# A change to a kernel

A Trainium2 kernel in Tile. Each change is traced through the code before it is run; then its result is given, and at the end why.

## The inputs

The reference program's inputs, by name, type and shape:

~~~text
x: float32 [16, 1024, 128]
adj: float32 [16, 1024, 1024]
nodemask: int32 [16, 1024]
L0_gnn_W_self_w: float32 [128, 128]
L0_gnn_W_self_b: float32 [128]
L0_gnn_W_nb_w: float32 [128, 128]
L0_gnn_W_nb_b: float32 [128]
L0_gnn_A1_w: float32 [256, 128]
L0_gnn_A1_b: float32 [128]
L0_gnn_A2_w: float32 [128, 1]
L0_gnn_A2_b: float32 [1]
L1_gnn_Wr1: float32 [128, 128]
L1_gnn_Wx1: float32 [128, 128]
L1_gnn_b1: float32 [128]
L1_gnn_g1: float32 [128]
L1_gnn_be1: float32 [128]
L1_gnn_Wr2: float32 [128, 128]
L1_gnn_Wx2: float32 [128, 128]
L1_gnn_b2: float32 [128]
L1_gnn_g2: float32 [128]
L1_gnn_be2: float32 [128]
L1_gnn_Wr3: float32 [128, 128]
L1_gnn_Wx3: float32 [128, 128]
L1_gnn_b3: float32 [128]
L1_gnn_g3: float32 [128]
L1_gnn_be3: float32 [128]
L1_gnn_Wl: float32 [384, 128]
L1_gnn_bl: float32 [128]
L2_gnn_W: float32 [128, 128]
L2_gnn_b: float32 [128]
L3_gnn_B: float32 [128, 128]
~~~

## The kernel

This version passes the check below. Parts that the changes do not touch are left out, as marked.

~~~python
from contextlib import ExitStack
import numpy as np
import concourse.bass as bass
import concourse.tile as tile
from concourse import mybir
from concourse._compat import with_exitstack
from concourse.masks import make_identity
F32 = mybir.dt.float32
F32R = mybir.dt.float32r
BF16 = mybir.dt.bfloat16
F16 = mybir.dt.float16
I32 = mybir.dt.int32
# ... lines 13 to 16 left out
PSUM = bass.MemoryType.PSUM
DRAM = bass.MemoryType.DRAM
B, N, F = 16, 1024, 128
P = 128
T = N // P
LN_EPS = 1e-5
# ... lines 23 to 30 left out
class Consts:
    pass
def load_consts(nc, cp, t):
    c = Consts()
# ... lines 35 to 37 left out
    nc.gpsimd.memset(c.eps, LN_EPS)
    c.mhalf = cp.tile([P, T], F32, name="mhalf")
    nc.gpsimd.memset(c.mhalf, -0.5)
    c.half = cp.tile([P, T], F32, name="half")
    nc.gpsimd.memset(c.half, 0.5)
    return c
def layernorm_tail(nc, small, c, z, mv, out):
    ve = small.tile([P, T], F32, name="ve")
    nc.gpsimd.tensor_tensor(ve, mv[:, :, 1], c.eps, ALU.add)
    rstd = small.tile([P, T], F32, name="rstd")
    nc.gpsimd.tensor_tensor(rstd, ve, c.mhalf, ALU.pow)
    for it in range(T):
        nc.vector.tensor_scalar(
            out[:, it, :], z[:, it, :], mv[:, it, 0:1], rstd[:, it : it + 1],
            op0=ALU.subtract, op1=ALU.mult,
        )
def row_stats(nc, small, z, mv, n=P):
    st = small.tile([P, 6], F32, name="st")
    nc.vector.bn_stats(st[:n], z)
    nc.vector.bn_aggr(mv, st[:n])
def load_mask(nc, cp, t):
    mask_i = cp.tile([P, B * T], I32, name="mask_i")
    nc.sync.dma_start(mask_i, t["mask_rows"])
    mf = cp.tile([P, B * T], F32, name="mf")
    nc.vector.tensor_copy(mf, mask_i)
    return mf
NG, W, C = 10, 104, 128
NP = NG * W
E = W + 1
LAST = N - (NG - 1) * W
BANDS = NG // 2
UNITS = NG + 1
CHUNKS = ((0, 4), (4, 8), (8, 11))
# ... lines 71 to 85 stand in the diff
    i = np.arange(P)
    same = i[:, None] == i[None, :]
    upper = i[:, None] < i[None, :]
    rank = np.zeros((P, E), np.float16)
    rank[:W, :W] = upper[:W, :W] + EDGE * same[:W, :W]
    rank[:W, W] = 1
    arrays["k_rank"] = rank
    offs = np.zeros((P, P), np.float16)
    offs[:W] = upper[:W]
    arrays["k_offs"] = offs
# ... lines 96 to 105 stand in the diff
    ep = ctx.enter_context(tc.tile_pool(name="t_e", bufs=1))
    cp = ctx.enter_context(tc.tile_pool(name="t_c", bufs=1))
    lp = ctx.enter_context(tc.tile_pool(name="t_l", bufs=2))
    sm = ctx.enter_context(tc.tile_pool(name="t_s", bufs=4))
    ps_w = ctx.enter_context(tc.tile_pool(name="t_pw", bufs=2, space=PSUM))
    ps_g = ctx.enter_context(tc.tile_pool(name="t_pg", bufs=3, space=PSUM))
    ps_a = ctx.enter_context(tc.tile_pool(name="t_pa", bufs=1, space=PSUM))
    def load(name, shape, dtype=F16):
        w = (cp if name == "k_id" else ep).tile(shape, dtype, name=name)
        nc.sync.dma_start(w, t[name])
        return w
    MT = [ep.tile([P, NG, (NG - 1) * W + P], F16, name=f"mask{i}") for i in range(2)]
    for m in MT:
        nc.gpsimd.memset(m[:W, :, N:], 0.0)
        nc.gpsimd.memset(m[64:W, NG - 1, :N], 0.0)
    QS = [ep.tile([P, UNITS, C], F16, name=f"qs{i}") for i in range(2)]
    for q in QS:
        nc.gpsimd.memset(q[:W, :, W:], 0.0)
# ... lines 124 to 137 stand in the diff
    k_id = load("k_id", [P, W])
    w_a2 = cp.tile([P, F], F32, name="w_a2")
    nc.sync.dma_start(w_a2, row_broadcast(t["L0_gnn_A2_w"], F))
    with tc.tile_pool(name="t_w", bufs=1) as wp:
        def weight(name, src, shape=[P, F]):
            w = wp.tile(shape, F32, name=name)
            nc.sync.dma_start(w, src)
            return w
        wsT = weight("wsT", t["wsT"])
        wnT = weight("wnT", t["wnT"])
        a1_i = weight("a1_i", t["L0_gnn_A1_w"][0:F, :])
        a1_j = weight("a1_j", t["L0_gnn_A1_w"][F : 2 * F, :])
        nc.sync.dma_start(w_all[:, :F], t["L0_gnn_W_nb_w"])
        nc.sync.dma_start(w_all[:, 3 * F :], t["L0_gnn_W_self_w"])
        pw = ps_w.tile([P, 512], F32, name="pw")
        nc.tensor.matmul(pw[:, :F], wsT, a1_i, start=True, stop=True)
        nc.tensor.matmul(pw[:, F : 2 * F], wnT, a1_j, start=True, stop=True)
        nc.scalar.copy(w_all[:, F : 3 * F], pw[:, : 2 * F])
# ... lines 156 to 158 left out
        nc.vector.tensor_copy(bs_all, bs.to_broadcast([P, P]))
        bn_all = wp.tile([P, P], F32, name="bn_all", tag="wnT")
        nc.vector.tensor_copy(bn_all, bn.to_broadcast([P, P]))
# ... lines 162 to 164 left out
        pw = ps_w.tile([P, 512], F32, name="pw")
        nc.tensor.matmul(pw[:, :F], bs_all, a1_i, start=True, stop=False)
        nc.tensor.matmul(pw[:, :F], bn_all, a1_j, start=False, stop=True)
        bias = wp.tile([P, 2, F], F32, name="bias")
        nc.vector.tensor_tensor(bias[:, 0, :], pw[:, :F], a1_b, ALU.add)
        nc.vector.tensor_tensor(bias[:, 1, :], row_s, row_n, ALU.add)
        rows = wp.tile([P, 2, F], F32, name="rows")
        part = wp.tile([P, 2, F], BF16, name="part")
        for k in range(3):
            nc.vector.tensor_copy(part, bias)
            nc.vector.tensor_tensor(bias, bias, part, ALU.subtract)
            if k == 0:
                nc.vector.tensor_scalar(rows, part, c.ident[:, 0:1], None, op0=ALU.mult)
            else:
                nc.vector.scalar_tensor_tensor(
                    rows, part, c.ident[:, k : k + 1], rows, op0=ALU.mult, op1=ALU.add
                )
        nc.vector.tensor_copy(bias3, rows)
    self_edge = cp.tile([P, B, NG], F32, name="self_edge")
    nc.sync.dma_start(self_edge, t["adj_diag"])
    nc.vector.tensor_scalar(self_edge, self_edge, 0.0, None, op0=ALU.is_gt)
    OWN = [ep.tile([P, NG, 2, F + 1], F32, name=f"own{i}") for i in range(2)]
    seen_one_way = cp.tile([P, B * BANDS, 2], F32, name="seen_one_way")
    seen_total = cp.tile([P, B], F32, name="seen_total")
    seen_score = cp.tile([P, B], F32, name="seen_score")
    seen_self = cp.tile([P, B * NG], F32, name="seen_self")
    seen_z = cp.tile([P, B * NG], F32, name="seen_z")
    for s in (seen_one_way, seen_total, seen_score, seen_self):
        nc.vector.memset(s, 0.0)
    nc.vector.memset(seen_z, 1.0)
    S = {}
    PA = [ps_a.tile([P, 512], F32, name=f"pa{k}") for k in range(3)]
    G3, OVER = 3 * (F + 1), 512 - 3 * (F + 1)
    def sums_of(s):
        if s < NG - 1:
# ... lines 200 to 519 stand in the diff
HALF = B // 2
def pattern_constants(arrays):
    i = np.arange(P)
    less = (i[:, None] < i[None, :]).astype(np.float16)
    same = (i[:, None] == i[None, :]).astype(np.float16)
    arrays["q_less"] = less
    arrays["q_slot"] = less - np.float16(1)
    arrays["q_same"] = same
    run = np.ones((P, N), np.float16)
    run[:, :P] = less + same * np.float16(1 + EDGE)
    arrays["q_run"] = run
    node = np.arange(1, N + 1).astype(np.float16)
    arrays["q_node"] = np.ascontiguousarray(np.broadcast_to(node.reshape(T, P).T[:, :, None], (P, T, P)))
    arrays["q_one_up"] = np.ascontiguousarray(np.broadcast_to(node[:P], (P, P)))
def rolling(tasks, most, lag):
    todo, active, ended = list(tasks), [], set()
    while todo or active:
        for task in list(todo):
            name, kind, steps, after = task
            same = [a for a in active if a[1] == kind]
            if len(same) < most[kind] and (not same or same[-1][3] >= lag) and ended.issuperset(after):
                active.append([name, kind, steps, 0])
                todo.remove(task)
        for a in list(active):
            try:
                next(a[2])
                a[3] += 1
            except StopIteration:
                active.remove(a)
                ended.add(a[0])
@with_exitstack
def phase_pattern(ctx, tc, t, c, mask_d, slots_d, x1_d, keep, flags):
# ... lines 552 to 555 left out
    wp = ctx.enter_context(tc.tile_pool(name="q_w", bufs=2))
    sm = ctx.enter_context(tc.tile_pool(name="q_s", bufs=4))
    lp = ctx.enter_context(tc.tile_pool(name="q_l", bufs=1))
    ps_s = ctx.enter_context(tc.tile_pool(name="q_ps", bufs=4, space=PSUM))
    ps_b = ctx.enter_context(tc.tile_pool(name="q_pb", bufs=2, space=PSUM))
    def load(name, shape, dtype=F16):
        w = kp.tile(shape, dtype, name=name)
        nc.sync.dma_start(w, t[name])
        return w
    less = load("q_less", [P, P])
    slot_m = load("q_slot", [P, P])
    same = load("q_same", [P, P])
    run = load("q_run", [P, N])
# ... lines 569 to 579 left out
    base = cp.tile([P, B, T, P], F16, name="base")
    RB = cp.tile([P, B, P], F16, name="rb")
    V = cp.tile([P, B, P], F32, name="v_all")
# ... lines 583 to 596 left out
    def slots(k, chosen, upto):
# ... lines 598 to 602 left out
        oh = wp.tile([P, T, P], F16, name="oh", bufs=3)
# ... lines 604 to 608 left out
    def nodes(k, oh, pc):
# ... lines 610 to 612 left out
        first = float(k % B * N)
# ... lines 614 to 616 left out
    def inner(k0, k1):
        k = slice(k0, k1)
        at = sm.tile([P, k1 - k0], F32, name="at")
# ... lines 620 to 629 left out
    def find(b):
# ... lines 631 to 659 left out
        for last in range(2):
# ... lines 661 to 671 left out
        oh = slots(b, cand, upto)
# ... lines 673 to 689 left out
        pg = ps_b.tile([P, T, P], F32, name="pg", tag="pb")
# ... lines 691 to 711 left out
        junk = sm.tile([P, P], BF16, name="junk_e", bufs=2)
        nc.vector.scalar_tensor_tensor(
            junk, pr[:, :P], num0[:, b : b + 1], half_same, op0=ALU.add, op1=ALU.mult,
            accum_out=early[:, b : b + 1],
# ... lines 716 to 719 left out
        pb = ps_b.tile([P, T, P], F32, name="pt", tag="pb")
# ... lines 721 to 736 left out
        def wide(name, dtype=F16):
# ... lines 738 to 767 left out
        nc.vector.scalar_tensor_tensor(up, rb, EDGE, rm, op0=ALU.is_ge, op1=ALU.is_gt)
        w1, w2 = tiny("w1"), tiny("w2")
        nc.vector.tensor_scalar(w1, h, EDGE, None, op0=ALU.add)
        nc.vector.scalar_tensor_tensor(w2, h, 2.0, big, op0=ALU.mult, op1=ALU.mult)
        nc.vector.tensor_scalar(w2, w2, EDGE, None, op0=ALU.add)
        py = ps_b.tile(shape, F32, name="py", tag="pb")
# ... lines 774 to 778 left out
        nc.vector.scalar_tensor_tensor(low, py, EDGE, y1, op0=ALU.is_ge, op1=ALU.mult)
# ... lines 780 to 789 left out
        own = wide("own")
# ... lines 791 to 804 left out
        pt = ps_b.tile(shape, F32, name="pt", tag="pb")
# ... lines 806 to 822 left out
        nc.scalar.activation(e1, pb, AF.Sign, bias=below[:, b : b + 1], scale=-1.0)
# ... lines 824 to 837 left out
        oh = slots(B + b, lone, upto)
# ... lines 839 to 873 left out
def phase_conv(ctx, tc, t, c, x1_d, x1T_d, slots_d, keep, uT_d):
    nc = tc.nc
    wp = ctx.enter_context(tc.tile_pool(name="b_w", bufs=2))
    cp = ctx.enter_context(tc.tile_pool(name="b_c", bufs=1))
    small = ctx.enter_context(tc.tile_pool(name="b_s", bufs=4))
    ps_q = ctx.enter_context(tc.tile_pool(name="b_pq", bufs=3, space=PSUM))
    ps_t = ctx.enter_context(tc.tile_pool(name="b_pt", bufs=2, space=PSUM))
    SETS = B + 4
    ORDER = [s for g in range(4) for s in (4 * g, 4 * g + 1, B + g, 4 * g + 2, 4 * g + 3)]
# ... lines 883 to 897 left out
        part = wp.tile([P, F], BF16, name="part", bufs=1)
# ... lines 899 to 912 left out
        shift = wp.tile([P, P], F32, name="shift", bufs=1)
        nc.vector.tensor_copy(shift, bn[:, 1:2].to_broadcast([P, P]))
        pt = ps_t.tile([P, 4, P], F32, name="pt")
# ... lines 916 to 918 left out
        pt = ps_t.tile([P, 4, P], F32, name="pt")
# ... lines 920 to 928 left out
    for layer in (1, 2, 3):
# ... lines 930 to 932 left out
        bias = wp.tile([P, F], F32, name="bias")
# ... lines 934 to 943 left out
        bias = spread(bias, "rows")
        if layer == 1:
            bias_u = bias
        H, Q, R, S, U = {}, {}, {}, {}, {}
# ... lines 948 to 963 left out
                    pt = ps_t.tile([P, 4, P], F32, name="pt")
# ... lines 965 to 969 left out
            pq = Q[i] = ps_q.tile([P, T, F], F32, name="pq")
# ... lines 971 to 980 left out
                    pt = ps_t.tile([P, 4, P], F32, name="pt")
# ... lines 982 to 1030 left out
                pt = ps_t.tile([P, 4, P], F32, name="pt")
# ... lines 1032 to 1053 left out
        mv = small.tile([P, 2], F32, name="mv")
# ... lines 1055 to 1064 left out
        sc = small.tile([P, 2], F32, name="sc")
# ... lines 1066 to 1090 left out
def phase_end(ctx, tc, t, c, x1_d, keep, uT_d, ys, out, flags):
# ... lines 1092 to 1094 left out
    wp = ctx.enter_context(tc.tile_pool(name="e_w", bufs=2))
    small = ctx.enter_context(tc.tile_pool(name="e_s", bufs=4))
    ps_p = ctx.enter_context(tc.tile_pool(name="e_pp", bufs=3, space=PSUM))
    ps_g = ctx.enter_context(tc.tile_pool(name="e_pg", bufs=3, space=PSUM))
    ps_t = ctx.enter_context(tc.tile_pool(name="e_pt", bufs=2, space=PSUM))
    S = {}
    def load(b):
        s = S[b] = Consts()
        s.x = wp.tile([P, T, F], F32, name="x", bufs=3)
        nc.sync.dma_start(s.x, x1_d[b].rearrange("(t p) f -> p t f", p=P))
        s.h = []
        for l in range(3):
            hT = wp.tile([P, N], F32, name=f"h{l}")
            nc.sync.dma_start(hT, uT_d[l][b])
            s.h.append(hT)
# ... lines 1110 to 1131 left out
            s.mv = small.tile([P, T, 2], F32, name="mv")
            s.rstd = small.tile([P, T], F32, name="rstd")
# ... lines 1134 to 1136 left out
        ve = small.tile([P, 4], F32, name="ve")
# ... lines 1138 to 1163 left out
            s.xT = wp.tile([P, N], F32, name="xT")
        pt = ps_t.tile([P, 4, P], F32, name="pt")
# ... lines 1166 to 1188 left out
        pg = ps_g.tile([P, F + 1], F32, name="pg")
# ... lines 1190 to 1197 left out
        pg = neighbours(b, it, vals[b % 2], F + 1)
# ... lines 1199 to 1217 left out
        pg = neighbours(b, it, s.v, F)
# ... lines 1219 to 1227 left out
            shift = small.tile([P, 4], F32, name="shift")
# ... lines 1229 to 1231 left out
    def store(b, half):
        s, y = S[b], ys[b % 2]
        for j in range(4):
            it = half * 4 + j
            nc.scalar.activation(
                y[:, it, :], s.x[:, it, :], AF.Identity, scale=s.rstd[:, it : it + 1],
                bias=s.shift[half][:, j : j + 1],
            )
        if half:
            nc.sync.dma_start(out[b].rearrange("(t p) f -> p t f", p=P), y)
    def negative(b, jt):
        junk = wp.tile([P, N], BF16, name="neg", bufs=1)
# ... lines 1244 to 1248 left out
    for half in range(2):
# ... lines 1250 to 1254 left out
    for half in range(2):
        turn(0, half)
    for half in range(2):
# ... lines 1258 to 1312 left out
    lp = ctx.enter_context(tc.tile_pool(name="a_l", bufs=2))
# ... lines 1314 to 1316 left out
    def load(name, src, shape):
        w = cp.tile(shape, F32, name=name)
        nc.sync.dma_start(w, src)
        return w
# ... lines 1321 to 1345 left out
        xT = lp.tile([P, N], F32, name="xT", bufs=1)
# ... lines 1347 to 1352 left out
        for w, bias, w2, bias2, to in (
            (w_self, b_self, a1_i, a1_b, d.aT), (w_nb, b_nb, a1_j, None, d.cT)
        ):
# ... lines 1356 to 1381 left out
        d.mv = lp.tile([P, T, 2], F32, name="mv_rows")
# ... lines 1383 to 1390 left out
        nc.vector.tensor_reduce(nmax, sc, AX.X, ALU.max, negate=True)
# ... lines 1392 to 1394 left out
        nc.scalar.activation(e, sc, AF.Exp, bias=nmax, accum_out=total)
# ... lines 1396 to 1399 left out
        for half in range(2):
# ... lines 1401 to 1425 left out
        xT1 = lp.tile([P, T, P], F32, name="x1T", tag="eT")
        for half in range(2):
# ... lines 1428 to 1433 left out
    for _ in prepare(0):
# ... lines 1435 to 1450 left out
            sc = ps_sc.tile([P, N], F32, name="sc")
# ... lines 1452 to 1473 left out
        for _ in g:
# ... lines 1475 to 1482 left out
    def load(name, src, shape):
        w = cp.tile(shape, F32, name=name)
        nc.sync.dma_start(w, src)
        return w
# ... lines 1487 to 1501 left out
    S = {}
    def build_rows(k, r0):
        if r0 == 0:
            S[k] = dp.tile([P, P, P], U8, name="S")
        ld = dp.tile([P, AC, P], F32, name="adj_seg")
# ... lines 1507 to 1514 left out
        ld = dp.tile([P, CH, P], U8, name="rt_seg")
# ... lines 1516 to 1539 left out
                    pt = ps_d.tile([P, 8, P], BF16, name="pt")
# ... lines 1541 to 1590 left out
    for _ in dilation():
# ... lines 1592 to 1600 left out
    ps_g = ctx.enter_context(tc.tile_pool(name="b_pg", bufs=4, space=PSUM))
# ... lines 1602 to 1614 left out
        bias = wp.tile([P, F], F32, name="bias")
# ... lines 1616 to 1619 left out
                pt = ps_t.tile([P, 4, P], F32, name="pt")
# ... lines 1621 to 1662 left out
                pg = ps_g.tile([P, F + 1], F32, name="pg")
# ... lines 1664 to 1675 left out
                junk = small.tile([P, F], F32, name="junk", bufs=2)
# ... lines 1677 to 1689 left out
        mv = small.tile([P, 2], F32, name="mv")
# ... lines 1691 to 1694 left out
        sc = small.tile([P, 2], F32, name="sc")
# ... lines 1696 to 1708 left out
    ps_g = ctx.enter_context(tc.tile_pool(name="c_pg", bufs=4, space=PSUM))
# ... lines 1710 to 1727 left out
        xT = wp.tile([P, N], F32, name="xT")
        for half in range(2):
            pt = ps_t.tile([P, 4, P], F32, name="pt")
# ... lines 1731 to 1734 left out
    S = {}
# ... lines 1736 to 1751 left out
        mv = small.tile([P, T, 2], F32, name="mv")
# ... lines 1753 to 1768 left out
        xT = turned(s.x)
# ... lines 1770 to 1775 left out
        mv = small.tile([P, T, 2], F32, name="mv")
        for it in range(T):
            pg = ps_g.tile([P, F + 1], F32, name="pg")
# ... lines 1779 to 1794 left out
        xT = turned(s.x)
# ... lines 1796 to 1800 left out
        mv = small.tile([P, T, 2], F32, name="mv")
        for it in range(T):
            pg = ps_g.tile([P, F + 1], F32, name="pg")
# ... lines 1804 to 1841 left out
    x1_d = [dram.tile([N, F], F32, name=f"x1_d{b}") for b in range(B)]
    x1T_d = dram.tile([B, F, N], F32, name="x1T_d")
    mask_d = dram.tile([B, N, N], F16, name="mask_d")
# ... lines 1845 to 1847 left out
    keep.index = cp.tile([P, 2 * B], I32, name="keep_index")
# ... lines 1849 to 1886 left out
    arrays = {k: np.ascontiguousarray(v) for k, v in inputs.items()}
# ... lines 1888 to 1918 left out
~~~

## The check

Each version is built for the chip and then run in the instruction-level simulator with its race detector on. The run must end, and the outputs must be finite and agree with the reference within bounds. A version can fail by a data race, a semaphore race, a deadlock, NaN or inf, wrong values, a read of memory that it has not written, or a refusal by the build. The simulator fills memory that was never written with NaN and refuses most reads of bytes that still belong to an earlier tile. Tile gives a tile its slot at its first write; tiles of one tag take their slots in the order in which the code first writes them, while other ready work may be reordered; a deadlock over slots is found when the kernel is built. The race detector takes semaphore waits and drains, with what follows from them, as order. Queue order serves between TensorE's matmuls and transposes, except in the row-tile case below; on another engine it does not order a compute instruction's write after an earlier compute instruction's read, whatever the distance. It also counts as data races, when nothing orders them, two engines on one PSUM bank and 32-partition quadrant, reads included; two matmuls from different row tiles of one tiling mode into one bank and quadrant; and two Pool instructions in which different Q7 cores both read or both write the same 16 partitions, the cores being counted from each operand's start partition. A wait on an engine's compute instruction covers its earlier compute instructions. Most reads of SBUF or PSUM bytes last written under another tensor's name are refused, padding included.

## Change 1, to the kernel above

~~~diff
--- before.py
+++ after.py
@@ -71,15 +71,6 @@
 EDGE = 256.0
 SCORE_MAX = 60.0
 FLAGS = 11
-def weave(*threads):
-    threads = [[g, n, 0] for g, n in threads if g is not None]
-    while threads:
-        t = min(threads, key=lambda x: x[2] / x[1])
-        try:
-            next(t[0])
-            t[2] += 1
-        except StopIteration:
-            threads.remove(t)
 def band(r):
     return [(i, j) for i in (r, NG - 1 - r) for j in range(i, NG)]
 def constants(arrays):
@@ -96,10 +87,20 @@
     step = (same.astype(np.float16) - (i[:, None] == i[None, :] + 1)).astype(np.float16)
     step[:, W:] = 0
     arrays["k_step"] = step
-    arrays["k_slot"] = np.ascontiguousarray(np.broadcast_to(i, (P, P)).astype(np.float16))
+    arrays["k_next"] = np.ascontiguousarray(np.broadcast_to(i + 1, (P, P)).astype(np.float16))
     arrays["k_slot_edge"] = np.ascontiguousarray(np.broadcast_to(i + EDGE, (P, P)).astype(np.float32))
     arrays["k_id"] = np.ascontiguousarray(np.broadcast_to(i[:W] + 1, (P, W)).astype(np.float16))
     arrays["k_id_col"] = (i[:, None] + 1).astype(np.float16)
+def as_traced(tc, first):
+    last = {}
+    for i in tc.nc.cur_bb.bb.instructions[first:]:
+        if i.engine in last:
+            tc.add_manual_dep(
+                i, last[i.engine].name,
+                mybir.DependencyInfo(mybir.DependencyClass.NoSync, mybir.DependencyReason.DATA),
+                reason="as_traced",
+            )
+        last[i.engine] = i
 @with_exitstack
 def phase_att(ctx, tc, t, c, x1_d, x1T_d, mask_d, flags):
     nc = tc.nc
@@ -124,14 +125,14 @@
     k_rank = load("k_rank", [P, E])
     k_offs = load("k_offs", [P, P])
     k_step = load("k_step", [P, P])
-    k_slot = load("k_slot", [P, C])
+    k_next = load("k_next", [P, C])
     k_slot_edge = load("k_slot_edge", [P, C], F32)
     k_id_col = load("k_id_col", [P, 1])
     w_all = ep.tile([P, 4 * F], F32, name="w_all")
     bias3 = ep.tile([P, 2, F], BF16, name="bias3")
     off_diag = ep.tile([P, W], F16, name="off_diag")
     nc.vector.tensor_scalar(off_diag, c.ident[:, :W], 0.0, None, op0=ALU.is_equal)
-    zeros = ep.tile([P, 512], BF16, name="zeros")
+    zeros = ep.tile([P, P], BF16, name="zeros")
     nc.vector.memset(zeros, 0.0)
     ones = ep.tile([P, W], BF16, name="ones_w")
     nc.vector.memset(ones, 1.0)
@@ -200,320 +201,442 @@
             return ((s // 3, s % 3 * (F + 1), slice(0, F + 1)),)
         return (0, G3, slice(0, OVER)), (1, G3, slice(OVER, F + 1))
     def clear(k):
-        nc.tensor.matmul(PA[k][:W], zeros[:, :W], zeros, start=True, stop=True, skip_group_check=True)
-    def masks(b):
-        mt = MT[b % 2]
-        engine, queue = (nc.gpsimd, nc.sync) if b else (nc.vector, nc.scalar)
-        for s in range(NG):
-            n = W if s < NG - 1 else LAST
-            ld = lp.tile([P, N], F32, name="ld")
-            queue.dma_start(ld[:n], t["adjT"][b, s * W : s * W + n, :])
-            engine.tensor_scalar(mt[:n, s, :N], ld[:n], 0.0, None, op0=ALU.is_gt)
-            d = mt[:n, s, s * W : (s + 1) * W]
-            engine.tensor_tensor(d, d, off_diag[:n], ALU.mult)
-            nc.sync.dma_start(mask_d[b, s * W : s * W + n, :], mt[:n, s, :N])
-            yield
-    def projections(b):
+        nc.tensor.matmul(
+            PA[k][:W].rearrange("p (a f) -> p a f", f=P), zeros[:, :W],
+            zeros.unsqueeze(1).to_broadcast([P, 4, P]), start=True, stop=True, skip_group_check=True,
+        )
+    def load_mask_rows(b, s):
+        n = W if s < NG - 1 else LAST
+        ld = lp.tile([P, N], F32, name="ld")
+        (nc.sync if b else nc.scalar).dma_start(ld[:n], t["adjT"][b, s * W : s * W + n, :])
+        return ld
+    def mask_rows(b, s, ld):
+        mt, n = MT[b % 2], W if s < NG - 1 else LAST
+        engine = nc.gpsimd if b else nc.vector
+        engine.tensor_scalar(mt[:n, s, :N], ld[:n], 0.0, None, op0=ALU.is_gt)
+        d = mt[:n, s, s * W : (s + 1) * W]
+        engine.tensor_tensor(d, d, off_diag[:n], ALU.mult)
+        return lambda: nc.sync.dma_start(mask_d[b, s * W : s * W + n, :], mt[:n, s, :N])
+    def begin(b):
         d = S[b] = Consts()
-        xT = lp.tile([P, NP], F32, name="xT", bufs=1)
-        nc.sync.dma_start(xT, t["xTp"][b])
+        d.xT = lp.tile([P, NP], F32, name="xT", bufs=1)
+        nc.sync.dma_start(d.xT, t["xTp"][b])
         d.parts = {}
         d.own = OWN[b % 2]
-        nc.gpsimd.memset(d.own[:W, :, 0, F : F + 1], 1.0)
         d.sc = lp.tile([P, BANDS * UNITS * 2], F32, name="sc")
-        nc.vector.memset(d.sc, 0.0)
+        nc.gpsimd.memset(d.sc, 0.0)
         d.off = lp.tile([P, BANDS * UNITS], F32, name="off")
-        nc.vector.memset(d.off, 0.0)
-        for s in (*range(4, NG), *range(4)):
-            pw = ps_w.tile([P, 512], F32, name="pw")
+        nc.gpsimd.memset(d.off, 0.0)
+    def projection(b, s):
+        d = S[b]
+        def products():
+            pw = d.pw = ps_w.tile([P, 512], F32, name="pw")
             nc.tensor.matmul(
-                pw[:W], xT[:, s * W : (s + 1) * W], w_all, start=True, stop=False, skip_group_check=True
+                pw[:W], d.xT[:, s * W : (s + 1) * W], w_all, start=True, stop=False, skip_group_check=True
             )
             nc.tensor.matmul(
                 pw[:W].rearrange("p (a f) -> p a f", f=F)[:, 1::2, :], ones, bias3, start=False, stop=True,
                 skip_group_check=True,
             )
+        def readers():
+            pw = d.pw
             hi = d.parts[s] = lp.tile([P, 2, 3 * F], F32R, name=f"parts{s}", bufs=1 if s < 4 else 2)
             z = sm.tile([P, F], F32, name="z_self", bufs=2)
             nc.scalar.copy(hi[:W, 0, :], pw[:W, : 3 * F])
+            nc.scalar.copy(z[:W], pw[:W, 2 * F : 3 * F])
             nc.scalar.copy(d.own[:W, s, :, :F], pw[:W].rearrange("p (a f) -> p a f", f=F)[:, ::3, :])
-            nc.scalar.copy(z[:W], pw[:W, 2 * F : 3 * F])
-            yield
             nc.vector.tensor_tensor(hi[:W, 1, :], pw[:W, : 3 * F], hi[:W, 0, :], ALU.subtract)
             nc.vector.tensor_tensor(z[:W], pw[:W, F : 2 * F], z[:W], ALU.add)
             k = b * NG + s
             nc.vector.scalar_tensor_tensor(
                 z[:W], z[:W], 0.0, w_a2[:W], op0=ALU.max, op1=ALU.mult, accum_out=seen_self[:W, k : k + 1]
             )
-            yield
+        return products, readers
+    def self_weight(b):
+        d = S[b]
         d.es = sm.tile([P, NG], F32, name="es", bufs=2)
-        k = slice(b * NG, (b + 1) * NG)
-        nc.scalar.activation(d.es[:W], seen_self[:W, k], AF.Exp)
-        yield
+        nc.scalar.activation(d.es[:W], seen_self[:W, b * NG : (b + 1) * NG], AF.Exp)
         nc.gpsimd.tensor_tensor(d.es[:W], d.es[:W], self_edge[:W, b, :], ALU.mult)
-        yield
-    OH = {}
-    def blocks(b, r):
-        d = S[b]
-        mt = MT[b % 2]
-        todo = band(r)
-        k = b * BANDS + r
-        pw = ps_w.tile([P, 512], F32, name="pw")
-        for n, (i, j) in enumerate(todo):
+    V = {}
+    def pieces():
+        return [(n0, min(4, UNITS - n0)) for n0 in range(0, UNITS, 4)]
+    def block(x):
+        if x not in V and x < B * BANDS:
+            v = V[x] = Consts()
+            v.x = x
+            b, v.r = divmod(x, BANDS)
+            v.d, v.mt, v.q, v.todo = S[b], MT[b % 2], QS[x % 2], band(v.r)
+        return V.get(x)
+    def counts(v, pw):
+        for n, (i, j) in enumerate(v.todo):
             nc.tensor.matmul(
-                pw[:, n : n + 1], mt[:W, j, i * W : i * W + P], k_rank[:W, W : W + 1], start=True, stop=True
+                pw[:, n : n + 1], v.mt[:W, j, i * W : i * W + P], k_rank[:W, W : W + 1], start=True, stop=True
             )
-        cnt = sm.tile([P, UNITS], F16, name="cnt", bufs=2)
-        nc.scalar.copy(cnt[:W], pw[:W, :UNITS])
-        yield
-        nc.tensor.matmul(pw[:, 16 : 16 + UNITS], k_offs[:W], cnt[:W], start=True, stop=True)
-        off = d.off[:E, r * UNITS : (r + 1) * UNITS]
-        nc.scalar.copy(off, pw[:E, 16 : 16 + UNITS])
-        yield
-        g = sm.tile([P, UNITS, C], F16, name="g", bufs=1)
+    def copy_counts(v, pw):
+        v.cnt = sm.tile([P, UNITS], F16, name="cnt", bufs=3)
+        nc.scalar.copy(v.cnt[:W], pw[:W, :UNITS])
+    def offsets(v, pw):
+        nc.tensor.matmul(pw[:, :UNITS], k_offs[:W], v.cnt[:W], start=True, stop=True)
+    def copy_offsets(v, pw):
+        v.off = v.d.off[:E, v.r * UNITS : (v.r + 1) * UNITS]
+        nc.scalar.copy(v.off, pw[:E, :UNITS])
+    def beyond(v, n0, m):
+        if n0 == 0:
+            v.g = sm.tile([P, UNITS, C], F16, name="g", bufs=1)
+        g = v.g[:E, n0 : n0 + m, :]
+        nc.gpsimd.tensor_tensor(
+            g, k_next[:E].unsqueeze(1).to_broadcast([E, m, C]),
+            v.off[:, n0 : n0 + m].unsqueeze(2).to_broadcast([E, m, C]), ALU.subtract,
+        )
+        nc.gpsimd.tensor_scalar(g, g, 1.0, 0.0, op0=ALU.min, op1=ALU.max)
+    def ranks(v, n0, m, pw):
+        pq = pw[:, : 4 * W].rearrange("p (n w) -> p n w", w=W)
+        nc.tensor.matmul(
+            pq[:, :m, :], k_offs[:W], v.cnt[:W, n0 : n0 + m].unsqueeze(2).to_broadcast([W, m, W]),
+            start=True, stop=False,
+        )
+        for n in range(m):
+            i, j = v.todo[n0 + n]
+            nc.tensor.matmul(
+                pq[:, n, :], v.mt[:W, j, i * W : i * W + P], k_rank[:W, :W], start=False, stop=n == m - 1
+            )
+    def copy_ranks(v, n0, m, pw):
+        pq = pw[:, : 4 * W].rearrange("p (n w) -> p n w", w=W)
+        nc.scalar.copy(v.q[:W, n0 : n0 + m, :W], pq[:W, :m, :])
+    def one_way(v, half):
+        i = (v.r, NG - 1 - v.r)[half]
+        at, nb = half * (NG - v.r), NG - i
+        junk = sm.tile([P, NG, W], BF16, name="one_way", bufs=1)
+        nc.vector.scalar_tensor_tensor(
+            junk[:W, :nb, :], v.q[:W, at : at + nb, :W], EDGE,
+            v.mt[:W, i, i * W : NP].rearrange("p (n w) -> p n w", w=W),
+            op0=ALU.is_ge, op1=ALU.not_equal, accum_out=seen_one_way[:W, v.x, half : half + 1],
+        )
+    def steps(v, n0, m, pw):
+        nc.tensor.matmul(
+            pw[:, : m * C].rearrange("p (n c) -> p n c", c=C), k_step[:E], v.g[:E, n0 : n0 + m, :],
+            start=True, stop=True,
+        )
+    def copy_steps(v, n0, m, pw):
+        if n0 == 0:
+            v.o = sm.tile([P, UNITS, 2, C], BF16, name="oh_b", bufs=1)
+        nc.scalar.copy(
+            v.o[:W, n0 : n0 + m, 0, :], pw[:W, : m * C].rearrange("p (n c) -> p n c", c=C)
+        )
+    def others(v, n0, m, pw):
+        for n in range(m):
+            nc.tensor.matmul(
+                pw[:, n * C : (n + 1) * C], v.q[:W, n0 + n, :], v.o[:W, n0 + n, 0, :], start=True, stop=True
+            )
+    def copy_others(v, n0, m, pw):
+        if n0 == 0:
+            v.ends = lp.tile([P, UNITS, 2, C], F32R, name="oh")
         nc.vector.tensor_tensor(
-            g[:E],
-            k_slot[:E].unsqueeze(1).to_broadcast([E, UNITS, C]),
-            off.unsqueeze(2).to_broadcast([E, UNITS, C]),
-            ALU.is_ge,
-        )
-        yield
-        q = QS[k % 2]
-        for n0 in range(0, UNITS, 4):
-            m = min(4, UNITS - n0)
-            pw = ps_w.tile([P, 512], F32, name="pw")
-            pq = pw[:, : 4 * W].rearrange("p (n w) -> p n w", w=W)
-            nc.tensor.matmul(
-                pq[:, :m, :], k_offs[:W], cnt[:W, n0 : n0 + m].unsqueeze(2).to_broadcast([W, m, W]),
-                start=True, stop=False,
-            )
-            for n in range(m):
-                i, j = todo[n0 + n]
-                nc.tensor.matmul(
-                    pq[:, n, :], mt[:W, j, i * W : i * W + P], k_rank[:W, :W], start=False, stop=n == m - 1
-                )
-            nc.scalar.copy(q[:W, n0 : n0 + m, :W], pq[:W, :m, :])
-            yield
-        at = 0
-        for half, i in enumerate((r, NG - 1 - r)):
-            nb = NG - i
-            junk = sm.tile([P, NG, W], BF16, name="one_way", bufs=1)
-            nc.vector.scalar_tensor_tensor(
-                junk[:W, :nb, :], q[:W, at : at + nb, :W], EDGE,
-                mt[:W, i, i * W : NP].rearrange("p (n w) -> p n w", w=W),
-                op0=ALU.is_ge, op1=ALU.not_equal, accum_out=seen_one_way[:W, k, half : half + 1],
-            )
-            at += nb
-            yield
-        o = sm.tile([P, UNITS, 2, C], BF16, name="oh_b", bufs=1)
-        wide = OH[b, r] = Consts()
-        wide.ends = lp.tile([P, UNITS, 2, C], F32R, name="oh")
-        for n0 in range(0, UNITS, 4):
-            m = min(4, UNITS - n0)
-            pw = ps_w.tile([P, 4, C], F32, name="pw")
-            nc.tensor.matmul(pw[:, :m, :], k_step[:E], g[:E, n0 : n0 + m, :], start=True, stop=True)
-            nc.scalar.copy(o[:W, n0 : n0 + m, 0, :], pw[:W, :m, :])
-            yield
-        for n0 in range(0, UNITS, 4):
-            m = min(4, UNITS - n0)
-            pw = ps_w.tile([P, 4, C], F32, name="pw")
-            for n in range(m):
-                nc.tensor.matmul(pw[:, n, :], q[:W, n0 + n, :], o[:W, n0 + n, 0, :], start=True, stop=True)
-            nc.vector.tensor_tensor(
-                o[:W, n0 : n0 + m, 1, :], pw[:W, :m, :],
-                k_slot_edge[:W].unsqueeze(1).to_broadcast([W, m, C]), ALU.is_equal,
-            )
-            nc.scalar.copy(wide.ends[:W, n0 : n0 + m], o[:W, n0 : n0 + m])
-            yield
-        pw = ps_w.tile([P, 512], F32, name="pw")
+            v.o[:W, n0 : n0 + m, 1, :], pw[:W, : m * C].rearrange("p (n c) -> p n c", c=C),
+            k_slot_edge[:W].unsqueeze(1).to_broadcast([W, m, C]), ALU.is_equal,
+        )
+    def widen(v, n0, m):
+        nc.scalar.copy(v.ends[:W, n0 : n0 + m], v.o[:W, n0 : n0 + m])
+    def numbers(v, pw):
         for n in range(UNITS):
             for e in range(2):
                 nc.tensor.matmul(
-                    pw[:, 2 * n + e : 2 * n + e + 1], o[:W, n, e, :], k_id_col[:W], start=True, stop=True
-                )
-            if n % 4 == 3:
-                yield
-        wide.ids = sm.tile([P, 2 * UNITS], F16, name="ids", bufs=3)
-        nc.scalar.copy(wide.ids, pw[:, : 2 * UNITS])
-        yield
+                    pw[:, 2 * n + e : 2 * n + e + 1], v.o[:W, n, e, :], k_id_col[:W], start=True, stop=True
+                )
+    def copy_numbers(v, pw):
+        v.ids = sm.tile([P, 2 * UNITS], F16, name="ids", bufs=3)
+        nc.scalar.copy(v.ids, pw[:, : 2 * UNITS])
+    def bank_job(*parts):
+        bank = []
+        def products():
+            bank.append(ps_w.tile([P, 512], F32, name="pw"))
+            for f, g, args, at in parts:
+                f(*args, bank[0][:, at:])
+        def readers():
+            for f, g, args, at in parts:
+                g(*args, bank[0][:, at:])
+        return products, readers
+    def block_job(x, s):
+        if s < 6:
+            v = block(x + 1)
+            f, g = ((steps, copy_steps), (others, copy_others))[s // 3]
+            return [bank_job((f, g, (v, *pieces()[s % 3]), 0))] if v else []
+        v, w, z = block(x + 2), block(x + 3), block(x + 1)
+        parts = []
+        if v:
+            parts.append((ranks, copy_ranks, (v, *pieces()[s - 8]), 0))
+        if s == 8 and w:
+            parts.append((counts, copy_counts, (w,), 4 * W))
+        if s == 10 and w:
+            parts.append((offsets, copy_offsets, (w,), 4 * W))
+        if s == 10 and z:
+            parts.append((numbers, copy_numbers, (z,), 4 * W + 16))
+        return [bank_job(*parts)] if parts else []
     def reversed_parts(x, step=1):
         return bass.AP(
             tensor=x.tensor, offset=x.offset + 2 * F, ap=[list(x.ap[0]), [-F * step, 4 - step], [1, F]]
         )
-    G = {}
-    def gather(b, r, lo, hi):
-        d = S[b]
-        wide = OH[b, r]
-        todo = band(r)
+    G, WE = {}, {}
+    def numbered(b, r, lo, hi):
         n = 2 * (hi - lo)
-        we = lp.tile([P, 8, W], F32, name="we")
+        we = WE[b, r, lo] = lp.tile([P, 8, W], F32, name="we")
         nc.vector.tensor_tensor(
             we[:, :n, :], k_id.unsqueeze(1).to_broadcast([P, n, W]),
-            wide.ids[:, 2 * lo : 2 * hi].unsqueeze(2).to_broadcast([P, n, W]), ALU.is_equal,
-        )
-        hg = lp.tile([P, 4, 2, F + 1], F32, name="hg", bufs=3)
-        G[b, r, lo] = we, hg
-        for u in range(lo, hi):
-            i, j = todo[u]
-            own, other = wide.ends[:W, u, 0, :], wide.ends[:W, u, 1, :]
-            pg = ps_g.tile([P, 4, F], F32, name="pg")
-            flat = pg.rearrange("p a f -> p (a f)")
-            ways = 2 if j > i else 1
-            first, step = (0, 1) if ways == 2 else (F, 2)
-            for p in range(2):
+            V[b * BANDS + r].ids[:, 2 * lo : 2 * hi].unsqueeze(2).to_broadcast([P, n, W]), ALU.is_equal,
+        )
+    def gather(b, r, u):
+        d, wide = S[b], V[b * BANDS + r]
+        i, j = band(r)[u]
+        own, other = wide.ends[:W, u, 0, :], wide.ends[:W, u, 1, :]
+        pg = ps_g.tile([P, 4, F], F32, name="pg")
+        flat = pg.rearrange("p a f -> p (a f)")
+        ways = 2 if j > i else 1
+        first, step = (0, 1) if ways == 2 else (F, 2)
+        for p in range(2):
+            nc.tensor.matmul(
+                flat[:, first : 3 * F], own, d.parts[i][:W, p, first:], start=p == 0, stop=False,
+                skip_group_check=True,
+            )
+        for p in range(2):
+            nc.tensor.matmul(
+                pg[:, 1::step, :], other, reversed_parts(d.parts[j][:W, p, :], step), start=False,
+                stop=p == 1, skip_group_check=True,
+            )
+        return pg, ways
+    def score(b, r, u, pg, ways):
+        d = S[b]
+        at = (r * UNITS + u) * 2
+        for e in range(ways):
+            junk = sm.tile([P, F], BF16, name="junk", bufs=2)
+            nc.vector.scalar_tensor_tensor(
+                junk, pg[:, 1 + e, :], 0.0, w_a2, op0=ALU.max, op1=ALU.mult,
+                accum_out=d.sc[:, at + e : at + e + 1],
+            )
+    def weigh(b, r, u, pg, ways):
+        d = S[b]
+        hg = G[b, r, u] = lp.tile([P, 2, F + 1], F32, name="hg", bufs=9)
+        at = (r * UNITS + u) * 2
+        nc.scalar.activation(hg[:, :ways, F], d.sc[:, at : at + ways], AF.Exp)
+        for e in range(ways):
+            nc.scalar.activation(hg[:, e, :F], pg[:, 3 - 3 * e, :], AF.Copy, scale=hg[:, e, F : F + 1])
+    def scatter(b, r, u):
+        hg, lo = G.pop((b, r, u)), min(u // 4, len(CHUNKS) - 1) * 4
+        we = WE[b, r, lo]
+        i, j = band(r)[u]
+        for e, s in enumerate((i, j)[: 2 if j > i else 1]):
+            for bank, at, part in sums_of(s):
                 nc.tensor.matmul(
-                    flat[:, first : 3 * F], own, d.parts[i][:W, p, first:], start=p == 0, stop=False,
-                    skip_group_check=True,
-                )
-            for p in range(2):
-                nc.tensor.matmul(
-                    pg[:, 1::step, :], other, reversed_parts(d.parts[j][:W, p, :], step), start=False,
-                    stop=p == 1, skip_group_check=True,
-                )
-            at = (r * UNITS + u) * 2
-            for e in range(ways):
-                junk = sm.tile([P, F], F32, name="junk", bufs=2)
-                nc.vector.scalar_tensor_tensor(
-                    junk, pg[:, 1 + e, :], 0.0, w_a2, op0=ALU.max, op1=ALU.mult,
-                    accum_out=d.sc[:, at + e : at + e + 1],
-                )
-            nc.scalar.activation(hg[:, u - lo, :ways, F], d.sc[:, at : at + ways], AF.Exp)
-            for e in range(ways):
-                nc.scalar.activation(
-                    hg[:, u - lo, e, :F], pg[:, 3 - 3 * e, :], AF.Copy, scale=hg[:, u - lo, e, F : F + 1]
-                )
-            yield
-    def scatter(b, r, lo, hi):
-        we, hg = G.pop((b, r, lo))
-        todo = band(r)
-        for u in range(lo, hi):
-            i, j = todo[u]
-            for e, s in enumerate((i, j)[: 2 if j > i else 1]):
-                for bank, at, part in sums_of(s):
-                    nc.tensor.matmul(
-                        PA[bank][:W, at : at + part.stop - part.start], we[:, 2 * (u - lo) + e, :],
-                        hg[:, u - lo, e, part], start=False, stop=True, skip_group_check=True,
+                    PA[bank][:W, at : at + part.stop - part.start], we[:, 2 * (u - lo) + e, :],
+                    hg[:, e, part], start=False, stop=True, skip_group_check=True,
+                )
+    def collect(b, k):
+        d = S[b]
+        for s in (*range(3 * k, 3 * k + 3), NG - 1):
+            for bank, at, part in sums_of(s):
+                if bank == k:
+                    nc.vector.scalar_tensor_tensor(
+                        d.own[:W, s, 0, part], d.own[:W, s, 0, part], d.es[:W, s : s + 1],
+                        PA[k][:W, at : at + part.stop - part.start], op0=ALU.mult, op1=ALU.add,
                     )
-            yield
-        if hi == UNITS:
-            OH.pop((b, r))
-    def collect(b):
+    def end_load(b):
         d = S[b]
         d.x = lp.tile([P, NG, F], F32, name="x_rows", bufs=1)
         nc.sync.dma_start(d.x[:W], t["xp"][b].rearrange("(s p) f -> p s f", p=W))
-        for k in range(3):
-            for s in (*range(3 * k, 3 * k + 3), NG - 1):
-                for bank, at, part in sums_of(s):
-                    if bank == k:
-                        nc.vector.scalar_tensor_tensor(
-                            d.own[:W, s, 0, part], d.own[:W, s, 0, part], d.es[:W, s : s + 1],
-                            PA[k][:W, at : at + part.stop - part.start], op0=ALU.mult, op1=ALU.add,
-                        )
-            if b + 1 < B:
-                clear(k)
-            yield
-    def finish(b):
-        d = S.pop(b)
-        x, h = d.x, d.own[:, :, 0, :]
-        k = slice(b * NG, (b + 1) * NG)
-        nc.vector.tensor_copy(seen_z[:W, k], h[:W, :, F])
-        rz = sm.tile([P, NG], F32, name="rz", bufs=2)
-        nc.vector.tensor_scalar(rz[:W], h[:W, :, F], 1e-20, None, op0=ALU.max)
-        nc.vector.reciprocal(rz[:W], rz[:W])
-        yield
-        mv = sm.tile([P, NG, 2], F32, name="mv", bufs=2)
-        rstd = sm.tile([P, NG], F32, name="rstd", bufs=2)
-        shift = sm.tile([P, NG], F32, name="shift", bufs=2)
-        for s in (*range(4, NG), *range(4)):
-            nc.vector.scalar_tensor_tensor(
-                h[:W, s, :F], h[:W, s, :F], rz[:W, s : s + 1], d.own[:W, s, 1, :F], op0=ALU.mult, op1=ALU.add
-            )
-            if s % 2:
-                yield
-            nc.vector.scalar_tensor_tensor(
-                x[:W, s, :], h[:W, s, :F], 0.0, x[:W, s, :], op0=ALU.max, op1=ALU.add
-            )
-            row_stats(nc, sm, x[:W, s, :], mv[:W, s, :], W)
-            yield
+    def end_seen(b):
+        d = S[b]
         nc.vector.tensor_reduce(seen_total[:, b : b + 1], d.off, AX.X, ALU.max)
         nc.vector.tensor_reduce(seen_score[:, b : b + 1], d.sc, AX.X, ALU.max)
+    def end_divide(b):
+        d = S[b]
+        h, k = d.own[:, :, 0, :], slice(b * NG, (b + 1) * NG)
+        d.rz = sm.tile([P, NG], F32, name="rz", bufs=2)
+        d.mv = sm.tile([P, NG, 2], F32, name="mv", bufs=2)
+        d.rstd = sm.tile([P, NG], F32, name="rstd", bufs=2)
+        d.shift = sm.tile([P, NG], F32, name="shift", bufs=2)
+        nc.vector.tensor_copy(seen_z[:W, k], h[:W, :, F])
+        nc.vector.tensor_scalar(d.rz[:W], h[:W, :, F], 1e-20, None, op0=ALU.max)
+        nc.vector.reciprocal(d.rz[:W], d.rz[:W])
+    def end_group(b, s):
+        d = S[b]
+        x, h = d.x[:W, s, :], d.own[:W, s, 0, :F]
+        nc.vector.scalar_tensor_tensor(
+            h, h, d.rz[:W, s : s + 1], d.own[:W, s, 1, :F], op0=ALU.mult, op1=ALU.add
+        )
+        nc.vector.scalar_tensor_tensor(x, h, 0.0, x, op0=ALU.max, op1=ALU.add)
+        row_stats(nc, sm, x, d.mv[:W, s, :], W)
+    def end_root(b, lo=0, hi=NG):
+        d, s = S[b], slice(lo, hi)
         ve = sm.tile([P, NG], F32, name="ve", bufs=2)
-        nc.gpsimd.tensor_scalar(ve[:W], mv[:W, :, 1], LN_EPS, None, op0=ALU.add)
-        nc.gpsimd.tensor_tensor(rstd[:W], ve[:W], c.mhalf[:W, 0:1].to_broadcast([W, NG]), ALU.pow)
-        nc.gpsimd.tensor_tensor(shift[:W], mv[:W, :, 0], rstd[:W], ALU.mult)
-        nc.gpsimd.tensor_scalar(shift[:W], shift[:W], -1.0, None, op0=ALU.mult)
-        for _ in range(8 if b + 1 < B else 0):
-            yield
-        for s in range(NG):
-            nc.scalar.activation(
-                x[:W, s, :], x[:W, s, :], AF.Identity, scale=rstd[:W, s : s + 1], bias=shift[:W, s : s + 1]
-            )
-            yield
-        m = (NG - 1) * W
-        nc.gpsimd.dma_start(x1_d[b][:m].rearrange("(s p) f -> p s f", p=W), x[:W, : NG - 1, :])
-        nc.gpsimd.dma_start(x1_d[b][m:], x[:LAST, NG - 1, :])
-        for s0 in range(0, NG, 4):
-            m = min(4, NG - s0)
-            pw = ps_w.tile([P, 512], F32, name="pw")
+        nc.gpsimd.tensor_scalar(ve[:W, s], d.mv[:W, s, 1], LN_EPS, None, op0=ALU.add)
+        nc.gpsimd.tensor_tensor(
+            d.rstd[:W, s], ve[:W, s], c.mhalf[:W, 0:1].to_broadcast([W, hi - lo]), ALU.pow
+        )
+        nc.gpsimd.tensor_tensor(d.shift[:W, s], d.mv[:W, s, 0], d.rstd[:W, s], ALU.mult)
+        nc.gpsimd.tensor_scalar(d.shift[:W, s], d.shift[:W, s], -1.0, None, op0=ALU.mult)
+    def end_norm(b, s):
+        d = S[b]
+        x = d.x[:W, s, :]
+        nc.scalar.activation(x, x, AF.Identity, scale=d.rstd[:W, s : s + 1], bias=d.shift[:W, s : s + 1])
+    def end_store(b):
+        x, m = S[b].x, (NG - 1) * W
+        nc.sync.dma_start(x1_d[b][:m].rearrange("(s p) f -> p s f", p=W), x[:W, : NG - 1, :])
+        nc.sync.dma_start(x1_d[b][m:], x[:LAST, NG - 1, :])
+    def end_turn(b, s0):
+        x, m = S[b].x, min(4, NG - s0)
+        d = Consts()
+        def products():
+            pw = d.pt = ps_w.tile([P, 512], F32, name="pw")
             for s in range(m):
                 nc.tensor.transpose(pw[:, s * W : (s + 1) * W], x[:W, s0 + s, :], c.ident[:W, :W])
-            x1T = lp.tile([P, 4 * W], F32, name="x1T")
-            nc.scalar.copy(x1T[:, : m * W], pw[:, : m * W])
+        def readers():
+            x1T = d.x1T = lp.tile([P, 4 * W], F32, name="x1T")
+            nc.scalar.copy(x1T[:, : m * W], d.pt[:, : m * W])
+        def store():
             n = min(N - s0 * W, m * W)
-            nc.gpsimd.dma_start(x1T_d[b][:, s0 * W : s0 * W + n], x1T[:, :n])
-            yield
-            yield
+            nc.sync.dma_start(x1T_d[b][:, s0 * W : s0 * W + n], d.x1T[:, :n])
+        return products, readers, store
     for k in range(3):
         clear(k)
-    weave((masks(0), 1), (projections(0), 2))
-    weave((blocks(0, 0), 1))
-    todo = [(b, r, *ch) for b in range(B) for r in range(BANDS) for ch in CHUNKS]
-    PER = BANDS * len(CHUNKS)
-    fin = nxt = None
-    for k, (b, r, lo, hi) in enumerate(todo):
-        at = k % PER
-        if at == 0 and b + 1 < B:
-            side, parts = masks(b + 1), projections(b + 1)
-        if lo == 0 and k + 3 < len(todo):
-            nxt = blocks(*todo[k + 3][:2])
-        threads = [(gather(b, r, lo, hi), hi - lo)]
-        if k:
-            add, n = scatter(*todo[k - 1]), todo[k - 1][3] - todo[k - 1][2]
-            if b and at == 1:
-                add, n = after(collect(b - 1), add), n + 3
-            threads.append((add, n))
+    begin(0)
+    for b in range(2):
+        nc.gpsimd.memset(OWN[b][:W, :, 0, F : F + 1], 1.0)
+    for s in range(NG):
+        mask_rows(0, s, load_mask_rows(0, s))()
+        for f in projection(0, s):
+            f()
+    self_weight(0)
+    def run(*parts):
+        for f in bank_job(*parts):
+            f()
+    for x in range(3):
+        v = block(x)
+        run((counts, copy_counts, (v,), 0))
+        run((offsets, copy_offsets, (v,), 0))
+        if x == 2:
+            break
+        for n0, m in pieces():
+            beyond(v, n0, m)
+        for n0, m in pieces():
+            run((ranks, copy_ranks, (v, n0, m), 0))
+        if x == 1:
+            continue
+        for f, g in ((steps, copy_steps), (others, copy_others)):
+            for n0, m in pieces():
+                run((f, g, (v, n0, m), 0))
+                if f is others:
+                    widen(v, n0, m)
+        run((numbers, copy_numbers, (v,), 0))
+        for half in range(2):
+            one_way(v, half)
+    first = len(nc.cur_bb.bb.instructions)
+    ORDER = (*range(4, NG), *range(4))
+    SLOTS = BANDS * UNITS
+    END_GROUP = (6, 7, 10, 11, 16, 17, 21, 22, 27, 28)
+    owed, later = [], {}
+    ld = {}
+    def do(at, f, *args):
+        later.setdefault(at, []).append((f, args))
+    def mask_step(b, s):
+        store = mask_rows(b, s, ld.pop((b, s)))
+        do(at + 3, store)
+    for b in range(1, B):
+        base = (b - 2) * SLOTS + 40
+        for s in range(NG):
+            when = base + 4 * s if b > 1 else 3 * s
+            do(max(when - 3, 0), lambda b, s: ld.update({(b, s): load_mask_rows(b, s)}), b, s)
+            do(when, mask_step, b, s)
+    for at in range(B * SLOTS):
+        b, n = divmod(at, SLOTS)
+        r, u = divmod(n, UNITS)
+        x = at // UNITS
+        for f, args in later.pop(at, []):
+            f(*args)
+        jobs = []
+        if u in (6, 7):
+            if b + 1 < B:
+                jobs.append(projection(b + 1, ORDER[2 * r + u - 6]))
+        else:
+            jobs += block_job(x, u)
+        v = block(x + 1)
+        if v and u in (2, 4):
+            one_way(v, u == 4)
+        if v and 3 <= u < 6:
+            do(at + 1, widen, v, *pieces()[u - 3])
+        v = block(x + 2)
+        if v and u in (4, 6, 8):
+            beyond(v, *pieces()[u // 2 - 2])
         if b + 1 < B:
-            if at < 12:
-                threads.append((take(side, 1), 1))
-            if at >= 3:
-                threads.append((take(parts, 2), 2))
-        if nxt is not None:
-            threads.append((take(nxt, 7 if lo < 8 else 99), 7))
-        if fin is not None:
-            threads.append((take(fin, 4), 4))
-        weave(*threads)
-        if b and at == 1:
-            fin = finish(b - 1)
-    weave((scatter(*todo[-1]), 1))
-    for g in (fin, collect(B - 1), finish(B - 1)):
-        for _ in g:
-            pass
+            if n == 5:
+                begin(b + 1)
+            if n == 53:
+                do(at + 1, self_weight, b + 1)
+        if b:
+            if n == 0:
+                end_load(b - 1)
+            if 3 <= n < 6:
+                collect(b - 1, n - 3)
+            if n == 4:
+                end_seen(b - 1)
+            if n == 6:
+                end_divide(b - 1)
+                nc.gpsimd.memset(OWN[(b - 1) % 2][:W, :, 0, F : F + 1], 1.0)
+            if n in END_GROUP:
+                end_group(b - 1, ORDER[END_GROUP.index(n)])
+            if n == 30:
+                end_root(b - 1)
+            if 33 <= n < 33 + NG:
+                end_norm(b - 1, n - 33)
+            if n == 45:
+                end_store(b - 1)
+            if n in (46, 48, 50):
+                *job, store = end_turn(b - 1, 2 * (n - 46))
+                jobs.append(job)
+                do(at + 4, store)
+        pg = gather(b, r, u)
+        for f, g in jobs:
+            f()
+        if b and 4 <= n < 7:
+            clear(n - 4)
+        if u in (1, 3, 9):
+            lo = {1: 0, 3: 4, 9: 8}[u]
+            numbered(b, r, lo, dict(CHUNKS)[lo])
+        score(b, r, u, *pg)
+        for f, g in jobs:
+            g()
+        weigh(b, r, u, *pg)
+        owed.append((b, r, u))
+        if not (b and n in (3, 4, 5)):
+            for _ in range(2 if len(owed) > 4 else 1):
+                if len(owed) > 3:
+                    scatter(*owed.pop(0))
+    as_traced(tc, first)
+    b = B - 1
+    for k in sorted(later):
+        for f, args in later[k]:
+            f(*args)
+    for x in owed:
+        scatter(*x)
+    end_load(b)
+    for k in range(3):
+        collect(b, k)
+    end_seen(b)
+    end_divide(b)
+    for lo in (0, 5):
+        for s in range(lo, lo + 5):
+            end_group(b, s)
+        end_root(b, lo, lo + 5)
+        for s in range(lo, lo + 5):
+            end_norm(b, s)
+    end_store(b)
+    for s0 in range(0, NG, 4):
+        for f in end_turn(b, s0):
+            f()
     for k, (s, limit, op) in enumerate((
         (seen_one_way.rearrange("p a b -> p (a b)"), 0.0, ALU.is_gt), (seen_total, float(C), ALU.is_gt),
         (seen_score, SCORE_MAX, ALU.is_gt), (seen_self, SCORE_MAX, ALU.is_gt), (seen_z, 1e-20, ALU.is_lt),
     )):
         nc.vector.tensor_scalar(s, s, limit, None, op0=op)
         nc.vector.tensor_reduce(flags[:, k : k + 1], s, AX.X, ALU.max)
-def after(*gens):
-    for g in gens:
-        yield from g
-def take(g, n):
-    for _ in range(n):
-        try:
-            next(g)
-        except StopIteration:
-            return
-        yield
 KEEP = 10
 ROUNDS = 5
 GROUPS = ((0, 6), (6, 12), (12, 16))
~~~

### Trace

1. Hunks in order.
- `weave` goes.
- `k_slot` becomes `k_next` (i+1), and `as_traced` adds NoSync edges per engine.
- `zeros` shrinks from [P,512] to [P,P].
- `clear` broadcasts `zeros` into PA banks 0-2.
- The generators of `phase_att` become functions called from one loop over `B * SLOTS` = 880 slots, with tags `ld`, `xT`, `sc`, `off`, `pw`, `parts*`, `z_self`, `es`, `cnt` (2 to 3), `g`, `one_way`, `oh_b`, `oh`, `ids`, `we`, `hg` (now 9 small tiles), `pg`, `x_rows`, `x1T`, `ve`, and with MT, QS, OWN and PA.
- `x1_d` and `x1T_d` stores move to `nc.sync`.
- `after` and `take` go.

2. Space. `hg` was 3*4*2*129*4 = 12384 B and is now 9*2*129*4 = 9288 B. `zeros` loses 768 B, `junk` shrinks, and `cnt` gains one small buffer. SBUF use falls. PSUM stays 2 + 3 + 3 = 8 banks.

3. Does `clear` still cover the bank? The output is `PA[k][:W]` viewed as [104,4,128], 512 fp32, one bank, and the moving operand is [P,4,P] bf16. The Trainium skill's PSUM page says a first_mm matmul clears the bits of the whole bank over the written quadrants and overwrites; later `start=False` matmuls then add. The four quadrants of 104 partitions are covered.

4. `as_traced` fixes each engine's order, so a slot deadlock can arise if a new tile is first written, in trace order, before the last reader of the tile it replaces. Each tag must be checked for that.

5. `we` (2 buffers) is written at u = 1, 3, 9. In steady state three units stay in `owed`. At u=1, units 9, 10 of the last block and 0 are pending; the replaced tile is its chunk 4, already scattered. At u=3, units 0-2 are pending and chunk 8 is replaced. At u=9, units 6-8 are pending and chunk 0 is replaced. Unit 0 is scattered at slot 3, after its `we`. All point backwards.

6. The batch turn: with `b` nonzero, slots 3, 4, 5 scatter nothing. Lengths after append are 4, 5, 6, then 7 at n=6; two leave (5), n=7 gives 6 then 4, n=8 gives 5 then 3. The peak of 7 stays below `hg`'s 9. At n=9 the pending units are again 6-8 before `we` is taken.

7. Are PA sums mixed between batches? Slots 0, 1, 2 scatter units 8, 9, 10 of b-1. `collect(b - 1, n - 3)` reads banks 0, 1, 2 at n = 3, 4, 5, and `clear(n - 4)` runs at 4, 5, 6. The first scatter of batch b comes at n=6, after `clear(2)`. Group 9's two parts are read with banks 0 and 1, each before its clear. The order is right, and Tile orders the engines on each bank.

8. `pw` has two banks. At n=50 (u=6) `jobs` holds a projection and an `end_turn`; at 46 and 48 a block job and an `end_turn`. Two products precede two readers, so two banks suffice. At u=10 one bank holds ranks in 0..415, offsets 416..426 and numbers 432..453; the rank group finishes before another `start=True` clears bits, and nothing accumulates later.

9. Block pipeline, during block x. `steps(x+1)` at u=0-2 reads `g`; `beyond(x+2)` takes `g`'s one slot at u=4. `oh_b` is taken at u=0, while `numbers(x)` ran at u=10 of x-1 and the last `widen` of x by u=6 there. `widen(x+1)` runs at u=4-6, each after its `copy_others`. `ranks(x+2)` writes `QS[x % 2]` at u=8-10; `others(x+1)` reads the other QS. `cnt` of x+3 is taken at u=8 when x+2 is still needed; three buffers suffice. The prologue makes counts and offsets for 0-2, `beyond` and ranks for 0-1, and the rest of 0, which is what x=0 consumes.

10. Is `S[b+1]` there in time? Block 5 is first made at x=2, u=8, slot 30; `begin(1)` is at n=5. `sc` and `off` of b+1 replace b-1's, last read by `end_seen` at n=4. The full memset on Pool precedes `copy_offsets` and the scores.

11. Masks. For b=1 rows are written at 0, 3, ..., 27; counts of block 5 come at slot 30. For b=2 rows run at 40..76 into MT[0]; block 4's ranks end at slot 32 and its `one_way` at 37, and block 10's counts start at 85. `ld` keeps at most two: at slot 3 the list has mask row 1, then load row 2. `mask_step` uses the live loop `at`, so stores land three slots later.

12. OWN is shared by b-1 and b+1. `end_group(b-1)` runs at 6, 7, 10, 11, 16, 17, 21, 22, 27, 28; `projection(b+1)` overwrites the same ORDER indices at 6, 7, 17, 18, 28, 29, 39, 40, 50, 51. At 6 and 7 `end_group` is traced first, since job readers come later in the slot. The ones column is reset after `end_divide` reads it. `seen_self` is complete at 51, and `self_weight` runs at 54.

13. `parts0..3` have one buffer and are rewritten at 39, 40, 50, 51. Their last gathers are at n = 10, 21, 32, 43. `xT` is reloaded at n=5, after the projections of the previous batch ended at 51.

14. The end chain: `x_rows` loads at n=0, after `end_turn` at 50 of the previous batch. `end_root` at 30 follows the last group at 28; norms run 33-42, store 45. The third `x1T` at n=50 replaces the first, whose store is popped at the start of slot 50. The last columns are min(1024-832, 208) = 192, correct.

15. New operands: `beyond` on Pool uses f16 and fp32 SBUF inputs, no PSUM, starting at partition 0. i+1-off is an integer; clamped to 0..1 it equals the old `is_ge`. `k_next` is loaded under its own name. `junk` in BF16 only holds discarded products; the sum goes to fp32 `sc`, as `one_way` does with its BF16 scratch.

16. Is the manual edge the right way round? `add_manual_dep(i, last[i.engine].name` names the earlier instruction as the second argument. The printed lines do not show the builder's handling, or whether a NoSync edge could displace a data edge on one pair. Unseen phases might also use `weave` or `take`; nothing printed does.

17. Weighing: no backward slot cycle, stale read or PA mix was found. The riskiest new access is the projection's copy into OWN at n=6, closed by `end_group` being traced before the job readers. The residual risk is the edge call of step 16. The forecast is that it passes.

Verdict before the run: it passes the check (chance of passing: 77 in 100).

### Result

The version passed the check. It also gave the right result on a Trainium2 chip.

## Why change 1 passed

A near version read memory that it had not written, or went out of bounds:

~~~text
RuntimeError: Attempt to read data for sbuf tensor x1T_3592 (id: 585) accessed memory that's potentially conflicting with
  - x1T_3477 (line 491, id: 565)
~~~

From that version to this one (the hunks that bear on the fault; 12 others are left out):

~~~diff
--- before.py
+++ after.py
@@ -483,5 +484,5 @@
     def end_turn(b, s0):
         x, m = S[b].x, min(4, NG - s0)
-        d = S[b]
+        d = Consts()
         def products():
             pw = d.pt = ps_w.tile([P, 512], F32, name="pw")
@@ -590,8 +596,12 @@
         for f, g in jobs:
             f()
-            read.append(g)
+        if b and 4 <= n < 7:
+            clear(n - 4)
         if u in (1, 3, 9):
             lo = {1: 0, 3: 4, 9: 8}[u]
             numbered(b, r, lo, dict(CHUNKS)[lo])
+        score(b, r, u, *pg)
+        for f, g in jobs:
+            g()
         weigh(b, r, u, *pg)
         owed.append((b, r, u))
~~~

The easiest place to break was the deferred store in `end_turn`. Three calls are made in slots 46, 48 and 50 of a batch, and each store is queued by `do(at + 4, store)`. The closures read `d.pt` and `d.x1T` only when they are called. `d = Consts()` gives each call its own holder, so the store popped in slot 50 still names the first tile and the one in 52 the second. The third tile reuses the first one's slot only after that store, since `later.pop` opens the slot.

The near version had `d = S[b]`, one holder for all three calls. The second store, 416 columns wide (s0 = 4), then read the third tile. That tile's copy writes only 208 columns (m = 2). The other 208 columns still belong to the first `x1T`, because `x1T` comes from `lp` with two slots. This fits the message: a read of `x1T_3592` that conflicts with `x1T_3477`. That these are the third and first tile of a batch is likely. Running the readers in their own slot would not have cured it: slot 52 would still find the third tile.

The deciding rule comes from the code (late lookup of an attribute) and from the check's refusal of bytes that belong to an earlier tile.

The trace in hindsight. The forecast was right. Step 14 came nearest: it timed the `x1T` reuse correctly, but did not ask which tile each store names and never quoted `d = Consts()`. Step 17 ranked the OWN copy as riskiest.

Step 8 is false in "ranks in 0..415": at u=10 the piece has 3 units, so ranks fill 0..311. Step 13 is false in "last gathers are at n = 10, 21, 32, 43": groups 0 to 3 are last gathered at 9, 19, 29 and 39, still before the rewrites at 39, 40, 50 and 51. Neither harms the verdict.

Step 16 left the manual edge's handling open, as builder behaviour not printed; the pass settles that it builds and runs, and that no unseen phase needed `weave` or `take`.

To carry over. When generators become closures whose reads are deferred by some slots, check for each deferred call which tile its holder names at the time of the call, and whether that tile was written over the whole width read.
